# A change to a kernel

A Trainium2 kernel in raw Bass. Each change is traced through the code before it is run; then its result is given, and at the end why.

## The inputs

From the reference program:

~~~python
kernel_name = 'mk_macaron_d1_jaxref_r4_c60d41'
~~~

The reference program's inputs, by name, type and shape:

~~~text
L0_attn_x: float32 [16, 512, 256]
L0_attn_Wq: float32 [256, 256]
L0_attn_bq: float32 [256]
L0_attn_Wk: float32 [256, 256]
L0_attn_bk: float32 [256]
L0_attn_Wv: float32 [256, 256]
L0_attn_bv: float32 [256]
L0_attn_W0: float32 [256, 256]
L0_attn_b0: float32 [256]
L0_ffn_W_base: float32 [256, 256]
L0_ffn_b_base: float32 [256]
L0_ffn_W_enc: float32 [8, 256, 64]
L0_ffn_b_enc: float32 [8, 64]
L0_ffn_W_dec: float32 [8, 64, 256]
L0_ffn_b_dec: float32 [8, 256]
L0_ffn_W_down: float32 [8, 256, 64]
L0_ffn_b_down: float32 [8, 64]
L0_ffn_W_up: float32 [8, 64, 256]
L0_ffn_b_up: float32 [8, 256]
L0_ffn_connected_idx: int32 [8]
~~~

## The kernel

This version passes the check below. Parts that the changes do not touch are left out, as marked.

~~~python
from contextlib import ExitStack
import numpy as np
# ... lines 3 to 8 stand in the diff
ACT = mybir.ActivationFunctionType
AX = mybir.AxisListType
B, S, D = 16, 512, 256
H, HD = 16, 16
N, R = 8, 64
T = S // 128
C = D // 128
G = H // 4
NP = N // 2
# ... lines 18 to 23 left out
GT = D + 1 + R
CONST = dict(ident=128, half=N, less=N, cos=C * S, sin=C * S)
def constants():
    inv = (np.float32(1.0) / np.float32(10000.0) ** (np.arange(0, D, 2, dtype=np.float32) / np.float32(D)))
    ang = np.arange(S, dtype=np.float32)[:, None] * inv.astype(np.float32)[None, :]
    d = np.arange(D)
    cos = np.cos(ang)[:, d // 2].T.reshape(C, 128, S)
    sin = (np.sin(ang)[:, d // 2].T * np.where(d % 2, 1.0, -1.0)[:, None]).reshape(C, 128, S)
    n = np.arange(N)
    half = (np.arange(128)[:, None] // R == n[None, :] % 2)
    rows = [np.eye(128), half, np.tile(n - N, (128, 1)), *cos, *sin]
    return np.concatenate([r.astype(np.float32) for r in rows], axis=1)
class Batch:
    def __init__(self, number, odd):
        self.number, self.odd = number, odd % 2
    def __add__(self, d):
        return Batch(self.number + d, self.odd + d)
    def __sub__(self, d):
        return self + (-d)
def final(b):
# ... lines 44 to 49 stand in the diff
    def at(self, b, event):
        value = (b.number * self.per + event + 1) * self.unit
        return self.sem, max(value, 0) if isinstance(value, int) else value
QK = (("qk", 0, (15, 1)), ("ro1", 0, (16, 0)), ("ro2", 0, (17, 0)), ("ro3", 0, (18, 0)),
      ("ro1", 1, (17, 0)), ("ro2", 1, (18, 1)), ("ro3", 1, (19, 1)),
      ("qk", 2, (19, 0)), ("ro1", 2, (19, 1)), ("ro2", 2, (20, 1)), ("ro3", 2, (21, 1)),
      ("qk", 3, (20, 0)), ("ro1", 3, (20, 1)), ("ro2", 3, (22, 0)), ("ro3", 3, (23, 0)))
def schedule(do, i, now, old, new, load):
    p, n = i - 1, i + 1
    def step(name, *args):
        if name in do:
            do[name](*args)
    def dense(s, half):
        at = (s, half)
        if new and at == (16, 0): step("qk", n, 1)
        if now and half == 0 and s in (4, 8, 12, 16): step("mt", i, s // 4 - 1)
# ... lines 66 to 73 stand in the diff
            if at == (10, 0): step("zs", p, 1)
            for k, when in ((0, (13, 0)), (1, (14, 0)), (2, (16, 1)), (3, (17, 0))):
                if at == when:
                    step("gr", p, 1, k, 0)
                    step("gr", p, 1, k, 1)
            if at == (18, 0):
                step("cost", p, 1)
                step("pick", p, 1)
            if at == (21, 0): step("dn", p, 1)
        if new:
            if at == (0, 0): step("en", n, 0, 0)
            if at == (0, 1): step("en", n, 0, 1)
            if at == (1, 1): step("en", n, 0, 2)
            if at == (2, 0): step("en", n, 0, 3)
            if at == (2, 0): step("zs", n, 0)
            if at == (2, 1): step("gr", n, 0, 0, 0)
            if at == (3, 0): step("gr", n, 0, 0, 1)
            if at == (3, 1): step("gr", n, 0, 1, 0)
            if at == (4, 0):
                step("gr", n, 0, 1, 1)
# ... lines 94 to 101 stand in the diff
            if at == (11, 0): step("up", n, 0, 0)
            if at == (11, 1): step("st", n, 2, 0)
            if at == (12, 0): step("up", n, 0, 1)
            if at == (12, 1):
                step("st", n, 2, 1)
                step("rs", n, 2)
            if at == (13, 1):
                step("lx", n, 2, 0)
                step("lx", n, 2, 1)
            if at == (15, 0):
                step("tr", n, 2, 0)
                step("tr", n, 2, 1)
# ... lines 114 to 116 left out
        if old:
            if at == (1, 0): step("op", p, 1)
            if at == (1, 0): step("st", p, 1, 0)
            if at == (1, 1):
                step("st", p, 1, 1)
                step("rs", p, 1)
            if at == (3, 1): step("lx", p, 1, 0)
            if at == (4, 0): step("lx", p, 1, 1)
# ... lines 125 to 131 left out
        if old:
            if at == (22, 0): step("up", p, 1, 0)
            if at == (22, 1):
                step("up", p, 1, 1)
                step("store", p)
        if load:
            if at == (12, 1): step("load", i + 2)
            if at == (17, 0): step("st", i + 2, 0, 0)
            if at == (17, 1):
                step("st", i + 2, 0, 1)
                step("rs", i + 2, 0)
            if at == (18, 1):
                step("lx", i + 2, 0, 0)
                step("lx", i + 2, 0, 1)
        if at == (23, 0) and new:
            step("va", n, 0)
            step("va", n, 1)
        if at == (23, 1):
            if now: step("ot", i)
# ... lines 151 to 156 stand in the diff
                if 5 <= s < 21: step("s2", i, s - 5, half)
                if s < 16: step("s1", i, s, half)
                if s in (3, 7, 11, 15) and half: step("ms", i, s // 4)
                if 6 <= s < 22 and half == (s < 21): step("pv", i, s - 6)
            dense(s, half)
# ... lines 162 to 168 stand in the diff
    def one(i, number, odd):
        schedule(do, Batch(number, odd), now=0 <= i < B, old=1 <= i <= B, new=i + 1 < B, load=i + 2 < B)
    def known(i):
        one(i, i, i)
    for i in (-1, 0, 1):
        known(i)
    trips = (B - 4) // 2
# ... lines 176 to 178 left out
    for i in range(2 + 2 * trips, B + 1):
        known(i)
def macaron(nc, x_in, Wq, bq, Wk, bk, Wv, bv, W0, b0, W_base, b_base, W_enc, b_enc, W_dec, b_dec, W_down, b_down,
            W_up, b_up, connected_idx, const, out):
    with ExitStack() as ctx:
        def sb(name, shape, dt=F32):
            return ctx.enter_context(nc.sbuf_tensor(name, shape, dt))
        def sem(name):
# ... lines 187 to 194 stand in the diff
        bqk = sb("bqk", [128, 2, C])
        bd_t = sb("bd_t", [R, N])
        bd_sum = sb("bd_sum", [128, N])
        bdec = sb("bdec", [128, C, N])
        bv_bc, b0_bc = sb("bv_bc", [128, D]), sb("b0_bc", [128, D])
        be3 = sb("be3", [3, N * R], BF16)
        ones3 = sb("ones3", [3, 128], BF16)
        ones = sb("ones", [128, 128])
        cst = sb("cst", [128, sum(CONST.values())])
        ident_b = sb("ident_b", [128, 128], BF16)
        cidx = sb("cidx", [128, N])
        power = sb("power", [128, T, 1])
        ofs, v = 0, {}
        for name, width in CONST.items():
            v[name] = cst[:, ofs:ofs + width]
            ofs += width
        ident = v["ident"]
        xin = sb("xin", [128, T, D])
        x1 = [sb(f"x1_{o}", [128, T, D]) for o in range(2)]
# ... lines 214 to 222 stand in the diff
        loss = [sb(f"loss{f}", [128, N]) for f in range(2)]
        tiny = [sb(f"tiny{f}", [128, 4]) for f in range(2)]
# ... lines 225 to 234 stand in the diff
        stack = [[sb(f"stack{o}{a}", [KB + 2, H, S], BF16) for a in range(2)] for o in range(2)]
        va = sb("va", [128, T, H, 32])
        mx = sb("mx", [128, 2, 4 * T])
# ... lines 238 to 247 stand in the diff
        bank1, bank2, bank_o = ps[:, 0:2, :], ps[:, 2:4, :], ps[:, 4, :]
        late, early = ps[:, 5, :], [ps[:, 6, :], ps[:, 7, :]]
        def dense_bank(b, f, x):
            return late if f == 1 and not final(b) else early[x % 2]
        op_full = sig("op_full", 2)
        tr_full = [sig(f"tr_full{s}", C) for s in range(3)]
        en_full = [sig(f"en_full{f}", T) for f in range(2)]
        gr_full = [sig(f"gr_full{f}", NP) for f in range(2)]
# ... lines 256 to 260 left out
        mt_full = sig("mt_full", G)
        nt_full = sig("nt_full", T)
        ot_full = sig("ot_full", C)
        x_loaded = sig("x_loaded", 1, 16)
        stored = sig("stored", 1, 16)
        st_done = [sig(f"st_done{s}", T) for s in range(3)]
        mv_done = [sig(f"mv_done{s}", T) for s in range(3)]
# ... lines 268 to 273 stand in the diff
        z_step = [sig(f"z_step{f}", 5) for f in range(2)]
# ... lines 275 to 281 stand in the diff
        qb_done = sig("qb_done", 4)
        sh_done = sig("sh_done", 4)
        cos_done = sig("cos_done", 4)
        sin_done = sig("sin_done", 4)
        rope_done = sig("rope_done", 4)
        hi_done = sig("hi_done", 4)
        rest_done = sig("rest_done", 4)
        mi_done = sig("mi_done", 4)
        lo_done = sig("lo_done", 4)
# ... lines 291 to 303 left out
        rz_done = sig("rz_done", T)
        on_done = sig("on_done", T)
        oT_done = sig("oT_done", C)
        x2_done = sig("x2_done", 2)
        passed = sem("passed")
        s_first = sem("s_first")
        s_rest = sem("s_rest")
# ... lines 311 to 316 stand in the diff
        s_dec = sem("s_dec")
        s_ready = sem("s_ready")
        FIRST_LOADS, REST_LOADS = 8, 18
        block = ctx.enter_context(nc.Block())
        @block.sync
        def _(sp):
            x_view = x_in.rearrange("b (t p) d -> b p t d", p=128)
            o_view = out.rearrange("b (t p) d -> b p t d", p=128)
            def load(b):
                sp.wait_ge(*up_done[0].at(b - 1, 1))
                sp.dma_start(xin[:], x_view[b.number]).then_inc(x_loaded.sem, 16)
            def bring(signal, dst, src):
                sp.dma_start(dst, src).then_inc(signal, 16)
            enter(dict(load=load))
            with nc.allow_non_contiguous_dma(reason="small bias columns, once"):
                tables = CONST["ident"] + CONST["half"] + CONST["less"]
                bring(s_first, cst[:, 0:tables], const[:, 0:tables])
                bring(s_first, x1[0][0:1, 0:2, :],
                      b_enc.rearrange("(o a) r -> o a r", o=1).rearrange("o (a b) r -> o a (b r)", a=2))
# ... lines 336 to 342 stand in the diff
                for c in range(C):
                    bring(s_rest, wd_all[:, c], W_down[:, 128 * c:128 * c + 128, :].rearrange("n p r -> p n r"))
                    bring(s_rest, bqk[:, 0, c:c + 1], bq[128 * c:128 * c + 128].unsqueeze(1))
                    bring(s_rest, bqk[:, 1, c:c + 1], bk[128 * c:128 * c + 128].unsqueeze(1))
                bring(s_rest, wu_all[0:R], W_up.rearrange("n r d -> r n d"))
# ... lines 348 to 354 stand in the diff
                    bring(s_rest, w[:], a.rearrange("(c p) n -> p c n", p=128))
                bring(s_rest, bv_bc[:], bv.partition_broadcast(128))
                bring(s_rest, b0_bc[:], b0.partition_broadcast(128))
            def store(b):
                sp.wait_ge(*up_done[1].at(b, 1))
                sp.dma_start(o_view[b.number], x2[:]).then_inc(stored.sem, 16)
            def maxima(b, g):
# ... lines 362 to 365 left out
            def stack_up(b, k):
                sp.wait_ge(*lo_done.at(b, k))
# ... lines 368 to 370 left out
                for j, part in enumerate((Q_PARTS, K_PARTS)[k % 2]):
                    sp.dma_start(stack[b.odd][k % 2][HD * j:HD * j + HD, 8 * (k // 2):8 * (k // 2) + 8, :],
                                 scratch[b.odd][k][:, :, part, :].rearrange("h d n -> d h n")).then_inc(stacked[k].sem, 16)
            walk(sp, dict(load=load, store=store, mt=maxima, ro3=stack_up))
            sp.wait_ge(*stored.at(Batch(B - 1, 1), 0))
        @block.tensor
        def _(pe):
            def s1(b, hd, half):
# ... lines 379 to 393 left out
            def pv(b, n):
# ... lines 395 to 400 left out
                for a in range(4):
                    last = pe.matmul(bank_o[32 * a:32 * a + 32, :], va[:, t, 4 * g + a, :], pr[:, n % 2, a, :],
                                     start=(t == 0), stop=(t == T - 1))
                last.then_inc(pv_done.sem, 1)
            def maxima(b, g):
# ... lines 406 to 408 left out
                elif g == 1:
                    pe.wait_ge(*h_done[1].at(b - 1, 1))
                elif g == 2:
                    pe.wait_ge(*h_done[1].at(b - 1, T - 1))
                else:
                    pe.wait_ge(*r_done[1].at(b - 1, 1))
                pe.wait_ge(*mxl_done.at(b, g))
                pe.transpose(bank[0:32, 0:64].bitcast(BF16), mx2[:, g % 2, :, :].rearrange("p a b -> p (a b)"),
                             ident_b[:]).then_inc(mt_full.sem, 1)
            def transposed(b, s, c):
                bank = dense_bank(b, s, c)
                pe.wait_ge(*xn_done[s].at(b, T - 1))
                if s == 0:
                    pe.wait_ge(*va_done.at(b - 1, c))
# ... lines 423 to 428 stand in the diff
            def encode(b, f, t):
# ... lines 430 to 435 stand in the diff
                if f and t == 2 and not final(b):
# ... lines 437 to 444 stand in the diff
                late_f = f and not final(b)
                if part == 1:
                    pass
                elif p == 0:
                    pe.wait_ge(*h_done[f].at(b, T - 1))
                elif late_f or p >= 2:
                    pe.wait_ge(*r_done[f].at(b, p - (1 if late_f else 2)))
# ... lines 452 to 461 stand in the diff
                    last.then_inc(gr_full[f].sem, 1)
            def cost(b, f):
                bank = dense_bank(b, f, 0)
                pe.wait_ge(*z_step[f].at(b, 4))
                pe.wait_ge(*zm_done[f].at(b, 0))
                pe.matmul(bank[:, 0:N], ones[:], zt[f][:, 0, :], start=True, stop=False)
                pe.matmul(bank[:, 0:N], ones[:], z[f][:], start=False, stop=True).then_inc(cost_full[f].sem, 1)
            def down(b, f):
# ... lines 470 to 479 stand in the diff
                if half == 1:
                    pe.wait_ge(*(up_done[1].at(b, 0) if f and not final(b) else mid_done[f].at(b, 0)))
                elif f:
                    pe.wait_ge(*mid_done[1].at(b, 0))
# ... lines 484 to 493 stand in the diff
                if k == 0:
                    pe.wait_ge(*xT_done[2].at(b, C - 1))
                elif k >= 2:
# ... lines 497 to 503 stand in the diff
                pe.wait_ge(*qb_done.at(b, 2 + half))
# ... lines 505 to 511 stand in the diff
                bank = early[t % 2]
                if t >= 2:
                    pe.wait_ge(*on_done.at(b, t - 2))
                elif not final(b):
                    pe.wait_ge(*qb_done.at(b + 1, 2 + t))
                if t == 0:
                    pe.wait_ge(*raw_done.at(b, G - 1))
                for g in range(G):
                    last = pe.transpose(bank[:, 128 * g:128 * g + 128], raw[:, g, 128 * t:128 * t + 128], ident)
                last.then_inc(nt_full.sem, 1)
            def out_transposed(b):
                for c in range(C):
                    bank = early[c]
# ... lines 525 to 527 left out
                    for t in range(T):
                        last = pe.transpose(bank[:, 128 * t:128 * t + 128], on[:, t, 128 * c:128 * c + 128], ident)
                    last.then_inc(ot_full.sem, 1)
            def out_project(b, half):
                bank = late
                pe.wait_ge(*(x2_done.at(b, 0) if half else up_done[1].at(b - 1, 1)))
                if half == 0:
                    pe.wait_ge(*oT_done.at(b, C - 1))
                for t in range(2 * half, 2 * half + 2):
                    for c in range(C):
                        last = pe.matmul(bank[:, D * (t % 2):D * (t % 2) + D], oT[:, c, 128 * t:128 * t + 128],
                                         w_0[:, c, :], start=(c == 0), stop=(c == C - 1))
                last.then_inc(op_full.sem, 1)
# ... lines 541 to 547 stand in the diff
            last.then_inc(s_wt, 1)
            enter(do)
# ... lines 550 to 562 stand in the diff
            act.wait_ge(s_parts, 1)
            for n in range(3):
                act.dma_start(be3[n:n + 1, :], parts[0][0:1, n, :]).then_inc(s_row, 16)
            def s2(b, n, half):
                if half == 0:
                    act.wait_ge(*pv_done.at(b, n - 2))
                for a in range(2 * half, 2 * half + 2):
                    act.wait_ge(*s2_full.at(b, 4 * n + a))
                    act.activation(pr[:, n % 2, a, :], bank2[:, a % 2, :], ACT.Exp, scale=SCALE).then_inc(ex_done.sem, 1)
            def pv(b, n):
                g, t = divmod(n, T)
                if t == T - 1:
# ... lines 575 to 577 left out
                    act.copy(raw[:, g, :], bank_o).then_inc(raw_done.sem, 1)
            def maxima(b, g):
                bank = late
                act.wait_ge(*mt_full.at(b, g))
                act.wait_ge(*mq_done[g % 2].at(b, g // 2 - 1))
                act.copy(mT[:, g % 2, :], bank[0:32, 0:64].bitcast(BF16)).then_inc(mT_done.sem, 1)
            def transposed(b, s, c):
                if s < 2:
# ... lines 586 to 611 stand in the diff
                act.wait_ge(*lo_done.at(b, k - 2))
                if initial(b):
                    act.wait_ge(s_rest, 16 * REST_LOADS)
                act.activation(qb[k % 2][:], bank, ACT.Identity, bias=bqk[:, k % 2, k // 2:k // 2 + 1])\
                   .then_inc(qb_done.sem, 1)
            def high(b, k):
                act.wait_ge(*(put_done[k - 2].at(b, 0) if k >= 2 else put_done[k + 2].at(b - 1, 0)))
                act.wait_ge(*rope_done.at(b, k))
                act.copy(parts[k % 2][:, 0, :], qb[k % 2][:]).then_inc(hi_done.sem, 1)
            def middle(b, k):
                act.wait_ge(*rest_done.at(b, k))
                act.copy(parts[k % 2][:, 1, :], qb[k % 2][:]).then_inc(mi_done.sem, 1)
            def out_transposed(b):
                for c in range(C):
# ... lines 626 to 628 left out
                    act.copy(oT[:, c, :], early[c]).then_inc(oT_done.sem, 1)
            do = dict(s2=s2, pv=pv, mt=maxima, tr=transposed, en=encode, dn=down, qk=project,
                           ro2=high, ro3=middle, ot=out_transposed)
            enter(do)
            walk(act, do)
        @block.vector
        def _(dve):
            steps = [0]
            def link(ins):
                steps[0] += 1
                ins.then_inc(s_v, 1)
                dve.wait_ge(s_v, steps[0])
            def s1(b, hd, half):
# ... lines 642 to 645 left out
            def split_maxima(b, g):
# ... lines 647 to 650 left out
                dve.tensor_tensor(mx2[:, g % 2, 1, :], mx[:, g % 2, :], mx2[:, g % 2, 0, :], ALU.subtract)\
                   .then_inc(mxl_done.sem, 1)
            def statistics(b, s, half):
                src = (xin, x2, x1[b.odd])[s]
                dve.wait_ge(*(x_loaded.at(b, 0), x2_done.at(b, half), up_done[0].at(b, half))[s])
                for t in range(2 * half, 2 * half + 2):
                    dve.bn_stats(stats[s][:, t, :], src[:, t, :]).then_inc(st_done[s].sem, 1)
                for t in range(2 * half, 2 * half + 2):
                    dve.wait_ge(*st_done[s].at(b, t))
                    dve.sem_inc(passed, 1)
                    dve.bn_aggr(mv[s][:, t, :], stats[s][:, t, :]).then_inc(mv_done[s].sem, 1)
            def normalise(b, s, half):
                src = (xin, x2, x1[b.odd])[s]
                if half == 0:
                    if s == 2:
                        dve.wait_ge(*oT_done.at(b - 2, C - 1))
                    dve.wait_ge(*rs_done[s].at(b, 0))
# ... lines 668 to 673 stand in the diff
                if p == 0:
                    dve.wait_ge(*zm_done[f].at(b - 1, 0))
                bank = dense_bank(b, f, p)
                dve.wait_ge(*gr_full[f].at(b, p))
                dve.tensor_tensor_reduce(bank[:, 0:GT], bank[:, 0:GT], gram_w[:, p, :], 1.0, 0.0, ALU.mult, ALU.add,
                                         r[f][:, p:p + 1]).then_inc(r_done[f].sem, 1)
                if p == NP - 1:
                    dve.wait_ge(*r_done[f].at(b, NP - 1))
                    dve.tensor_tensor(z[f][:].rearrange("p (a e) -> p a e", e=2), r[f][:].unsqueeze(2).to_broadcast([128, NP, 2]),
                                      v["half"].rearrange("p (a e) -> p a e", e=2), ALU.mult).then_inc(zm_done[f].sem, 1)
            def cost(b, f):
                bank = dense_bank(b, f, 0)
                dve.wait_ge(*cost_full[f].at(b, 0))
                dve.tensor_copy(loss[f][:], bank[:, 0:N]).then_inc(loss_done[f].sem, 1)
            def choose(b, f):
                step, t = pick[f], tiny[f]
# ... lines 690 to 703 left out
            def up(b, f, half):
                bank = dense_bank(b, f, half)
# ... lines 706 to 708 left out
                dve.scalar_tensor_tensor(out=dst[:, q, :], in0=bank.rearrange("p (t d) -> p t d", d=D), scalar=0.5,
                                         in1=src[:, q, :], op0=ALU.mult, op1=ALU.add).then_inc(up_done[f].sem, 1)
            def values(b, half):
                if half == 0:
                    dve.wait_ge(*pv_done.at(b - 1, G * T - 1))
                bank = early[half]
                dve.wait_ge(*va_full.at(b, half))
                dve.tensor_tensor(va[:, 2 * half:2 * half + 2, :, 0:HD], bank.rearrange("p (t h d) -> p t h d", t=2, d=HD),
                                  bv_bc[:].rearrange("p (h d) -> p h d", d=HD).unsqueeze(1).to_broadcast([128, 2, H, HD]),
                                  ALU.add).then_inc(va_done.sem, 1)
            def swap(b, k):
                dve.wait_ge(*qb_done.at(b, k))
                dve.sem_inc(passed, 1)
                dve.stream_shuffle(qs[k % 2][:], qb[k % 2][:], [e ^ 1 for e in range(32)]).then_inc(sh_done.sem, 1)
                dve.wait_ge(*sh_done.at(b, k))
                dve.tensor_tensor(qs[k % 2][:], qs[k % 2][:], v["sin"][:, S * (k // 2):S * (k // 2) + S], ALU.mult).then_inc(sin_done.sem, 1)
            def low(b, k):
                dve.wait_ge(*mi_done.at(b, k))
                dve.tensor_tensor(parts[k % 2][:, 2, :], qb[k % 2][:], parts[k % 2][:, 1, :], ALU.subtract)\
                   .then_inc(lo_done.sem, 1)
            def natural(b, t):
# ... lines 730 to 732 left out
                rows = early[t % 2].rearrange("p (h e) -> p h e", e=32)
# ... lines 734 to 736 left out
                                  rz[:, t % 2, :].unsqueeze(2).to_broadcast([128, H, HD]), ALU.mult).then_inc(on_done.sem, 1)
            def out_project(b, half):
                if half == 0:
                    dve.wait_ge(*stored.at(b - 1, 0))
                    dve.wait_ge(*b0_done.at(b, 0))
                bank = late
                dve.wait_ge(*op_full.at(b, half))
# ... lines 744 to 750 stand in the diff
            link(dve.memset(ones[:], 1.0))
            link(dve.memset(ones3[:], 1.0))
# ... lines 753 to 759 stand in the diff
            link(dve.tensor_copy(parts[0][0:1, 1, :], be_rest))
# ... lines 761 to 774 stand in the diff
            link(dve.tensor_scalar(cidx[:], z[0][:], 0.0, float(N - 1), ALU.max, ALU.min))
            link(dve.tensor_scalar(gram_w[:, :, 0:D], w_dec, -2.0, None, ALU.mult))
            dve.wait_ge(s_wt, 2)
            for p in range(NP):
                for e in range(2):
                    q = slice(R * e, R * e + R)
                    dve.tensor_scalar(gram_w[q, p, D:D + 1], ps[q, 3, 10 * p + e:10 * p + e + 1], -1.0, None, ALU.mult)
                    dve.tensor_copy(gram_w[q, p, D + 1:GT], ps[q, 2, 128 * p + R * e:128 * p + R * e + R])
# ... lines 783 to 788 stand in the diff
        @block.gpsimd
        def _(pool):
            def deviations(b, s):
                pool.wait_ge(*mv_done[s].at(b, T - 1))
                pool.sem_inc(passed, 1)
                pool.tensor_scalar(rs[s][:], mv[s][:, :, 1:2], EPS, None, ALU.add).then_inc(eps_done[s].sem, 1)
                pool.wait_ge(*eps_done[s].at(b, 0))
                pool.tensor_tensor(rs[s][:], rs[s][:], power[:], ALU.pow).then_inc(rs_done[s].sem, 1)
            def bias_x1(b):
                pool.wait_ge(*xn_done[2].at(b, T - 1))
                x = x1[b.odd]
                pool.tensor_tensor(x[:], x[:], b0_bc[:].unsqueeze(1).to_broadcast([128, T, D]), ALU.add)\
                    .then_inc(b0_done.sem, 1)
            def rotate(b, k):
                q = qb[k % 2]
                pool.wait_ge(*sh_done.at(b, k))
                pool.tensor_tensor(q[:], q[:], v["cos"][:, S * (k // 2):S * (k // 2) + S], ALU.mult).then_inc(cos_done.sem, 1)
                pool.wait_ge(*cos_done.at(b, k))
                pool.wait_ge(*sin_done.at(b, k))
                pool.tensor_tensor(q[:], q[:], qs[k % 2][:], ALU.add).then_inc(rope_done.sem, 1)
            def rest(b, k):
                q = qb[k % 2]
                pool.wait_ge(*hi_done.at(b, k))
                pool.tensor_tensor(q[:], q[:], parts[k % 2][:, 0, :], ALU.subtract).then_inc(rest_done.sem, 1)
            def offsets(b, f):
                zs = z_step[f]
                pool.wait_ge(*loss_done[f].at(b - 1, 0))
                pool.wait_ge(*xT_done[f].at(b, C - 1))
                for c in range(C):
                    pool.sem_inc(passed, 1)
                    pool.tensor_scalar(zt[f][:, c, :], bdec[:, c, :], sx[f][:, c:c + 1], None, ALU.mult).then_inc(zs.sem, 1)
# ... lines 820 to 822 left out
                pool.tensor_tensor(zt[f][:, 0, :], zt[f][:, 0, :], bd_sum[:], ALU.add).then_inc(zs.sem, 1)
                pool.wait_ge(*zs.at(b, 3))
                pool.sem_inc(passed, 1)
                pool.tensor_scalar(zt[f][:, 0, :], zt[f][:, 0, :], sxx[f][:, 0:1], sxx[f][:, 1:2], ALU.add, ALU.add)\
                    .then_inc(zs.sem, 1)
            def choose(b, f):
                if initial(b):
# ... lines 830 to 852 stand in the diff
        "L0_attn_b0", "L0_ffn_W_base", "L0_ffn_b_base", "L0_ffn_W_enc", "L0_ffn_b_enc", "L0_ffn_W_dec", "L0_ffn_b_dec",
        "L0_ffn_W_down", "L0_ffn_b_down", "L0_ffn_W_up", "L0_ffn_b_up", "L0_ffn_connected_idx"]
def kernel(**inputs):
    import concourse.bacc as bacc
    from concourse.bass_utils import run_bass_kernel_spmd
    nc = bacc.Bacc("TRN2", target_bir_lowering=False, num_devices=1, dynamic_dma_scratch_size=1024)
    arrays, args = {}, []
# ... lines 860 to 863 left out
    args.append(nc.dram_tensor("out_0_dram", (B, S, D), F32, kind="ExternalOutput").ap())
# ... lines 865 to 867 left out
~~~

## The check

Each version is built for the chip and then run in the instruction-level simulator with its race detector on. The run must end, and the outputs must be finite and agree with the reference within bounds. A version can fail by a data race, a semaphore race, a deadlock, NaN or inf, wrong values, a read of memory that it has not written, or a refusal by the build. The simulator fills memory that was never written with NaN and refuses most reads of bytes that still belong to an earlier tile.

## Change 1, to the kernel above

~~~diff
--- before.py
+++ after.py
@@ -3,6 +3,7 @@
 import concourse.bass as bass
 from concourse import mybir
 F32 = mybir.dt.float32
+FR = mybir.dt.float32r
 BF16 = mybir.dt.bfloat16
 I32 = mybir.dt.int32
 ALU = mybir.AluOpType
@@ -44,6 +45,8 @@
     return isinstance(b.number, int) and b.number == B - 1
 def initial(b):
     return isinstance(b.number, int) and b.number == 0
+def at_most_last(b):
+    return Batch(B - 1, B - 1) if isinstance(b.number, int) and b.number > B - 1 else b
 class Signal:
     def __init__(self, sem, per, unit=1):
         self.sem, self.per, self.unit = sem, per, unit
@@ -66,8 +69,10 @@
         if old:
             if at == (0, 0): step("op", p, 0)
             if at == (5, 0): step("tr", p, 1, 0)
+            if at == (5, 1): step("tl", p, 1, 0)
             if at == (5, 1): step("tr", p, 1, 1)
-            if at == (6, 0): step("en", p, 1, 0)
+            if at == (6, 0): step("tl", p, 1, 1)
+            if at == (6, 1): step("en", p, 1, 0)
             if at == (7, 0): step("en", p, 1, 1)
             if at == (8, 1): step("en", p, 1, 2)
             if at == (9, 0): step("en", p, 1, 3)
@@ -94,8 +99,8 @@
                 step("gr", n, 0, 2, 0)
             if at == (4, 1): step("gr", n, 0, 2, 1)
             if at == (5, 0): step("gr", n, 0, 3, 0)
-            if at == (5, 1): step("gr", n, 0, 3, 1)
-            if at == (6, 1):
+            if at == (6, 0): step("gr", n, 0, 3, 1)
+            if at == (7, 0):
                 step("cost", n, 0)
                 step("pick", n, 0)
             if at == (10, 0): step("dn", n, 0)
@@ -151,6 +156,8 @@
             if load:
                 step("tr", i + 2, 0, 0)
                 step("tr", i + 2, 0, 1)
+                step("tl", i + 2, 0, 0)
+                step("tl", i + 2, 0, 1)
     for s in range(24):
         for half in (0, 1):
             if now:
@@ -162,7 +169,7 @@
 def enter(do):
     first = Batch(0, 0)
     for name, args in (("load", ()), ("st", (0, 0)), ("st", (0, 1)), ("rs", (0,)), ("lx", (0, 0)), ("lx", (0, 1)),
-                       ("tr", (0, 0)), ("tr", (0, 1))):
+                       ("tr", (0, 0)), ("tr", (0, 1)), ("tl", (0, 0)), ("tl", (0, 1))):
         if name in do:
             do[name](first, *args)
 def walk(engine, do):
@@ -187,8 +194,9 @@
             return ctx.enter_context(nc.semaphore(name))
         def sig(name, per, unit=1):
             return Signal(sem(name), per, unit)
-        w_q, w_k, w_v, w_0, w_b = (sb(n, [128, C, D]) for n in ("w_q", "w_k", "w_v", "w_0", "w_b"))
-        w_e = sb("w_e", [128, C, N, R])
+        w_q, w_k, w_v, w_0 = (sb(n, [128, C, D]) for n in ("w_q", "w_k", "w_v", "w_0"))
+        w_eh, w_el = (sb(n, [128, C, N, R], FR) for n in ("w_eh", "w_el"))
+        w_bh, w_bl = (sb(n, [128, C, D], FR) for n in ("w_bh", "w_bl"))
         wd_all = sb("wd_all", [128, C, N, R])
         wu_all = sb("wu_all", [R + 1, N, D])
         gram_w = sb("gram_w", [128, NP, GT])
@@ -214,9 +222,10 @@
         x2 = sb("x2", [128, T, D])
         xn = [sb(f"xn{s}", [128, T, D + 1 if s < 2 else D]) for s in range(2)]
         xn.append(sb("xn2", [128, T, D]))
-        xT = [sb(f"xT{s}", [128, C, S]) for s in range(3)]
+        xh, xl = ([sb(f"{n}{f}", [128, C, S], FR) for f in range(2)] for n in ("xh", "xl"))
+        xT = sb("xT", [128, C, S])
         stats, mv, rs = ([sb(f"{n}{s}", [128, T, w]) for s in range(3)] for n, w in (("st", 6), ("mv", 2), ("rs", 1)))
-        h = [sb(f"h{f}", [128, T, N * R]) for f in range(2)]
+        h = sb("h", [128, T, N * R])
         sx, sxx = ([sb(f"{n}{f}", [128, C]) for f in range(2)] for n in ("sx", "sxx"))
         r = [sb(f"r{f}", [128, NP]) for f in range(2)]
         z = [sb(f"z{f}", [128, N]) for f in range(2)]
@@ -225,10 +234,10 @@
         key = [sb(f"key{f}", [128, 2, N]) for f in range(2)]
         adapter = [sb(f"adapter{f}", [128, 1], I32) for f in range(2)]
         zt = [sb(f"zt{f}", [128, C, N]) for f in range(2)]
-        wd = [sb(f"wd{f}", [128, C, R]) for f in range(2)]
-        wu = [sb(f"wu{f}", [R + 1, D]) for f in range(2)]
+        wdh, wdl = (sb(n, [128, C, R], FR) for n in ("wdh", "wdl"))
+        wu = sb("wu", [R + 1, D])
         bdn = [sb(f"bdn{f}", [R, 1]) for f in range(2)]
-        mid = [sb(f"mid{f}", [R + 1, S]) for f in range(2)]
+        mid = sb("mid", [R + 1, S])
         qb = [sb(f"qb{k}", [128, S]) for k in range(2)]
         qs = [sb(f"qs{k}", [128, S]) for k in range(2)]
         parts = [sb(f"parts{k}", [128, 3, S], BF16) for k in range(2)]
@@ -238,10 +247,12 @@
         mx2 = sb("mx2", [128, 2, 2, 4 * T], BF16)
         mT = sb("mT", [2 * 4 * T, 2, 128], BF16)
         pr = sb("pr", [128, 2, 4, S])
+        w_e = pr[:, 0, 0:2, :].rearrange("p c (n r) -> p c n r", r=R)
+        w_b = pr[:, 0, 2, :].rearrange("p (c d) -> p c d", d=D)
         raw = sb("raw", [128, G, S])
         rz = sb("rz", [128, 2, H])
         on = xn[2]
-        oT = xT[2]
+        oT = xT
         scratch = [[nc.dram_tensor(f"scratch{o}{k}", [8, HD, 3, S], BF16, kind="Internal").ap() for k in range(4)]
                    for o in range(2)]
         ps = ctx.enter_context(nc.psum_tensor("ps", [128, 8, 512], F32))
@@ -268,6 +279,8 @@
         rs_done = [sig(f"rs_done{s}", 1) for s in range(3)]
         eps_done = [sig(f"eps_done{s}", 1) for s in range(3)]
         xn_done = [sig(f"xn_done{s}", T) for s in range(3)]
+        xh_done = [sig(f"xh_done{s}", C) for s in range(2)]
+        xl_done = [sig(f"xl_done{s}", C) for s in range(2)]
         xT_done = [sig(f"xT_done{s}", C) for s in range(3)]
         h_done = [sig(f"h_done{f}", T) for f in range(2)]
         r_done = [sig(f"r_done{f}", NP) for f in range(2)]
@@ -275,7 +288,7 @@
         zm_done = [sig(f"zm_done{f}", 1) for f in range(2)]
         loss_done = [sig(f"loss_done{f}", 1) for f in range(2)]
         pick = [sig(f"pick{f}", 6) for f in range(2)]
-        sel = [sig(f"sel{f}", 3) for f in range(2)]
+        sel = [sig(f"sel{f}", 4) for f in range(2)]
         mid_done = [sig(f"mid_done{f}", 1) for f in range(2)]
         up_done = [sig(f"up_done{f}", 2) for f in range(2)]
         b0_done = sig("b0_done", 1)
@@ -311,6 +324,7 @@
         s_const = sem("s_const")
         s_fill = sem("s_fill")
         s_row = sem("s_row")
+        s_split = sem("s_split")
         s_wt = sem("s_wt")
         s_v = sem("s_v")
         s_parts = sem("s_parts")
@@ -336,7 +350,7 @@
                 bring(s_first, cidx[:].bitcast(I32), connected_idx.partition_broadcast(128))
                 for c in range(C):
                     bring(s_first, bdec[:, c], b_dec[:, 128 * c:128 * c + 128].rearrange("n p -> p n"))
-                bring(s_first, h[1][:, 0:2, :].rearrange("p a (b c) -> p (a b) c", c=D),
+                bring(s_first, raw[:, 0:2, :].rearrange("p a (b c) -> p (a b) c", c=D),
                       W_dec.rearrange("(a b) r d -> (b r) a d", b=2))
                 for c in range(C):
                     bring(s_first, w_e[:, c], W_enc[:, 128 * c:128 * c + 128, :].rearrange("n p r -> p n r"))
@@ -348,7 +362,8 @@
                 bring(s_rest, wu_all[R:R + 1], b_up.unsqueeze(0))
                 bring(s_rest, x2[R:R + 1, 0, :], b_base.unsqueeze(0))
                 bring(s_rest, bd_t[:], b_down.rearrange("n r -> r n"))
-                for w, a in ((w_b, W_base), (w_q, Wq), (w_k, Wk)):
+                bring(s_rest, w_b, W_base.rearrange("(c p) n -> p c n", p=128))
+                for w, a in ((w_q, Wq), (w_k, Wk)):
                     bring(s_rest, w[:], a.rearrange("(c p) n -> p c n", p=128))
                 bring(s_rest, cst[:, tables:], const[:, tables:])
                 for w, a in ((w_v, Wv), (w_0, W0)):
@@ -423,6 +438,7 @@
                     pe.wait_ge(*oT_done.at(b - 2, c))
                 if s == 1 and c > 0 and not final(b):
                     pe.wait_ge(*xT_done[1].at(b, c - 1))
+                    pe.wait_ge(*xl_done[1].at(b, c - 1))
                 for t in range(T):
                     last = pe.transpose(bank[:, 128 * t:128 * t + 128], xn[s][:, t, 128 * c:128 * c + 128], ident)
                 last.then_inc(tr_full[s].sem, 1)
@@ -430,6 +446,7 @@
                 bank = dense_bank(b, f, t)
                 late_f = f and not final(b)
                 if t == 0:
+                    pe.wait_ge(*xl_done[f].at(b, C - 1))
                     pe.wait_ge(*xT_done[f].at(b, C - 1))
                 elif late_f or t >= 2:
                     pe.wait_ge(*h_done[f].at(b, t - (1 if late_f else 2)))
@@ -437,8 +454,9 @@
                     pe.wait_ge(*mT_done.at(b + 1, 1))
                 pe.matmul(bank, ones3[:], be3[:], start=True, stop=False)
                 for c in range(C):
-                    last = pe.matmul(bank, xT[f][:, c, 128 * t:128 * t + 128], w_e[:, c].rearrange("p n r -> p (n r)"),
-                                     start=False, stop=(c == C - 1))
+                    for x, w in ((xh, w_eh), (xh, w_el), (xl, w_eh)):
+                        last = pe.matmul(bank, x[f][:, c, 128 * t:128 * t + 128], w[:, c].rearrange("p n r -> p (n r)"),
+                                         start=False, stop=(c == C - 1 and x is xl))
                 last.then_inc(en_full[f].sem, 1)
             def gram(b, f, p, part):
                 bank = dense_bank(b, f, p)
@@ -452,10 +470,10 @@
                 if f and p == 2 and part == 0 and not final(b):
                     pe.wait_ge(*mT_done.at(b + 1, 3))
                 for t in range(2 * part, 2 * part + 2):
-                    pe.matmul(bank[:, 0:D + 1], h[f][:, t, 128 * p:128 * p + 128], xn[f][:, t, :],
+                    pe.matmul(bank[:, 0:D + 1], h[:, t, 128 * p:128 * p + 128], xn[f][:, t, :],
                               start=(t == 0), stop=(t == T - 1), skip_group_check=True)
                     for e in range(2):
-                        hh = h[f][:, t, 128 * p + R * e:128 * p + R * e + R]
+                        hh = h[:, t, 128 * p + R * e:128 * p + R * e + R]
                         last = pe.matmul(bank[R * e:R * e + R, D + 1:GT], hh, hh, start=False, stop=(t == T - 1),
                                          skip_group_check=True)
                 if part == 1:
@@ -470,10 +488,13 @@
                 bank = dense_bank(b, f, 1)
                 if initial(b):
                     pe.wait_ge(s_rest, 16 * REST_LOADS)
-                    pe.wait_ge(s_fill, 5)
-                pe.wait_ge(*sel[f].at(b, 2))
-                for c in range(C):
-                    last = pe.matmul(bank[0:R, :], wd[f][:, c, :], xT[f][:, c, :], start=(c == 0), stop=(c == C - 1))
+                    pe.wait_ge(s_fill, 4)
+                    pe.wait_ge(s_split, 2)
+                pe.wait_ge(*sel[f].at(b, 3))
+                for c in range(C):
+                    for w, x in ((wdh, xh), (wdl, xh), (wdh, xl)):
+                        last = pe.matmul(bank[0:R, :], w[:, c, :], x[f][:, c, :], start=(c == 0 and w is wdh and x is xh),
+                                         stop=(c == C - 1 and x is xl))
                 last.then_inc(dn_full[f].sem, 1)
             def up(b, f, half):
                 bank = dense_bank(b, f, half)
@@ -484,10 +505,11 @@
                 for t in range(2 * half, 2 * half + 2):
                     o = bank[:, D * (t % 2):D * (t % 2) + D]
                     for c in range(C):
-                        pe.matmul(o, xT[f][:, c, 128 * t:128 * t + 128], w_b[:, c, :], start=(c == 0), stop=False)
+                        for n, (x, w) in enumerate(((xh, w_bh), (xh, w_bl), (xl, w_bh))):
+                            pe.matmul(o, x[f][:, c, 128 * t:128 * t + 128], w[:, c, :], start=(c == 0 and n == 0), stop=False)
                     if t == 0 and f == 0:
                         pe.wait_ge(*mid_done[f].at(b, 0))
-                    last = pe.matmul(o, mid[f][:, 128 * t:128 * t + 128], wu[f][:], start=False, stop=True)
+                    last = pe.matmul(o, mid[:, 128 * t:128 * t + 128], wu[:], start=False, stop=True)
                 last.then_inc(up_full[f].sem, 1)
             def project(b, k):
                 bank = early[k % 2]
@@ -497,7 +519,7 @@
                     pe.wait_ge(*qb_done.at(b, k - 2))
                 w, m = (w_q, w_k)[k % 2], k // 2
                 for c in range(C):
-                    last = pe.matmul(bank, w[:, c, 128 * m:128 * m + 128], xT[2][:, c, :], start=(c == 0), stop=(c == C - 1))
+                    last = pe.matmul(bank, w[:, c, 128 * m:128 * m + 128], xT[:, c, :], start=(c == 0), stop=(c == C - 1))
                 last.then_inc(qk_full.sem, 1)
             def values(b, half):
                 bank = early[half]
@@ -505,7 +527,7 @@
                 pe.wait_ge(*on_done.at(b - 1, 2 + half))
                 for t in range(2 * half, 2 * half + 2):
                     for c in range(C):
-                        last = pe.matmul(bank[:, D * (t % 2):D * (t % 2) + D], xT[2][:, c, 128 * t:128 * t + 128],
+                        last = pe.matmul(bank[:, D * (t % 2):D * (t % 2) + D], xT[:, c, 128 * t:128 * t + 128],
                                          w_v[:, c, :], start=(c == 0), stop=(c == C - 1))
                 last.then_inc(va_full.sem, 1)
             def natural(b, t):
@@ -541,7 +563,7 @@
             do = dict(s1=s1, s2=s2, pv=pv, mt=maxima, tr=transposed, en=encode, gr=gram, cost=cost, dn=down,
                           up=up, qk=project, va=values, nt=natural, ot=out_transposed, op=out_project)
             pe.wait_ge(s_first, 16 * FIRST_LOADS)
-            w_dec = h[1][:, 0:2, :].rearrange("p a (b c) -> p (a b) c", c=D)
+            w_dec = raw[:, 0:2, :].rearrange("p a (b c) -> p (a b) c", c=D)
             for p in range(NP):
                 for c in range(C):
                     last = pe.transpose(ps[:, c, 128 * p:128 * p + 128], w_dec[:, p, 128 * c:128 * c + 128], ident)
@@ -550,13 +572,14 @@
             pe.wait_ge(s_dec, 1)
             for p in range(NP):
                 for c in range(C):
-                    w = h[1][:, 2 + c, 128 * p:128 * p + 128]
+                    w = raw[:, 2 + c, 128 * p:128 * p + 128]
                     pe.matmul(ps[:, 2, 128 * p:128 * p + 128], w, w, start=(c == 0), stop=(c == C - 1))
                 for c in range(C):
-                    w = h[1][:, 2 + c, 128 * p:128 * p + 128]
+                    w = raw[:, 2 + c, 128 * p:128 * p + 128]
                     last = pe.matmul(ps[:, 3, 8 * p:8 * p + N], w, bdec[:, c, :], start=(c == 0), stop=(c == C - 1))
             last.then_inc(s_wt, 1)
             pe.wait_ge(s_row, 48)
+            pe.wait_ge(s_split, 1)
             walk(pe, do)
         @block.scalar
         def _(act):
@@ -586,26 +609,34 @@
                     if c == 0:
                         act.wait_ge(*z_step[s].at(b - 1, 4))
                         act.wait_ge(*up_done[s].at(b - 1, 1))
+                        if s == 0:
+                            act.wait_ge(*r_done[0].at(b - 1, NP - 1))
+                            act.wait_ge(*r_done[1].at(b - 3, NP - 1))
+                        else:
+                            act.wait_ge(*lo_done.at(at_most_last(b + 1), 3))
                     bank = dense_bank(b, s, c)
+                    whole, squares = ((h[:, c, :], h[:, 2 + c, :]), (qb[c][:], qs[c][:]))[s]
                     act.wait_ge(*tr_full[s].at(b, c))
-                    act.activation(xT[s][:, c, :], bank, ACT.Identity, accum_out=sx[s][:, c:c + 1])
-                    act.activation(bank, bank, ACT.Square, accum_out=sxx[s][:, c:c + 1]).then_inc(xT_done[s].sem, 1)
+                    act.activation(whole, bank, ACT.Identity, accum_out=sx[s][:, c:c + 1])
+                    act.copy(xh[s][:, c, :], bank).then_inc(xh_done[s].sem, 1)
+                    act.activation(squares, bank, ACT.Square, accum_out=sxx[s][:, c:c + 1]).then_inc(xT_done[s].sem, 1)
                 else:
                     if c == 0:
                         act.wait_ge(*x2_done.at(b - 2, 1))
                     act.wait_ge(*tr_full[s].at(b, c))
-                    act.copy(xT[s][:, c, :], early[c]).then_inc(xT_done[s].sem, 1)
+                    act.copy(xT[:, c, :], early[c]).then_inc(xT_done[s].sem, 1)
             def encode(b, f, t):
-                if t == 0:
-                    act.wait_ge(*r_done[f].at(b - 1, NP - 1))
+                if t == 0 and f == 1:
+                    act.wait_ge(*r_done[1].at(b - 1, NP - 1))
+                    act.wait_ge(*r_done[0].at(at_most_last(b + 2), NP - 1))
                 bank = dense_bank(b, f, t)
                 act.wait_ge(*en_full[f].at(b, t))
-                act.activation(h[f][:, t, :], bank, ACT.Relu).then_inc(h_done[f].sem, 1)
+                act.activation(h[:, t, :], bank, ACT.Relu).then_inc(h_done[f].sem, 1)
             def down(b, f):
                 bank = dense_bank(b, f, 1)
                 act.wait_ge(*dn_full[f].at(b, 0))
                 act.wait_ge(*sel[f].at(b, 1))
-                act.activation(mid[f][0:R, :], bank[0:R, :], ACT.Relu, bias=bdn[f][:, 0:1]).then_inc(mid_done[f].sem, 1)
+                act.activation(mid[0:R, :], bank[0:R, :], ACT.Relu, bias=bdn[f][:, 0:1]).then_inc(mid_done[f].sem, 1)
             def project(b, k):
                 bank = early[k % 2]
                 act.wait_ge(*qk_full.at(b, k))
@@ -668,6 +699,10 @@
                 for t in range(2 * half, 2 * half + 2):
                     dve.tensor_scalar(xn[s][:, t, 0:D], src[:, t, :], mv[s][:, t, 0:1], rs[s][:, t, :],
                                       ALU.subtract, ALU.mult).then_inc(xn_done[s].sem, 1)
+            def low_part(b, s, c):
+                whole = (h[:, c, :], qb[c][:])[s]
+                dve.wait_ge(*xh_done[s].at(b, c))
+                dve.tensor_tensor(xl[s][:, c, :], whole, xh[s][:, c, :].bitcast(F32), ALU.subtract).then_inc(xl_done[s].sem, 1)
             def gram(b, f, p, part):
                 if part == 0:
                     return
@@ -744,7 +779,7 @@
                 q = slice(2 * half, 2 * half + 2)
                 dve.tensor_tensor(x2[:, q, :], bank.rearrange("p (t d) -> p t d", d=D), x1[b.odd][:, q, :], ALU.add)\
                    .then_inc(x2_done.sem, 1)
-            do = dict(s1=s1, ms=split_maxima, st=statistics, lx=normalise, gr=gram, cost=cost, pick=choose, up=up, va=values,
+            do = dict(s1=s1, ms=split_maxima, st=statistics, lx=normalise, tl=low_part, gr=gram, cost=cost, pick=choose, up=up, va=values,
                            ro1=swap, ro3=low, nt=natural,
                            op=out_project)
             dve.memset(power[:], -0.5).then_inc(s_const, 1)
@@ -753,7 +788,7 @@
             for o in range(2):
                 link(dve.memset(xn[o][:, :, D:D + 1], 1.0))
             dve.wait_ge(s_first, 16 * FIRST_LOADS)
-            w_dec = h[1][:, 0:2, :].rearrange("p a (b c) -> p (a b) c", c=D)
+            w_dec = raw[:, 0:2, :].rearrange("p a (b c) -> p (a b) c", c=D)
             be, be_rest = (x1[o][0:1, 0:2, :].rearrange("p a b -> p (a b)") for o in range(2))
             link(dve.tensor_copy(parts[0][0:1, 0, :], be))
             link(dve.tensor_tensor(be_rest, be, parts[0][0:1, 0, :], ALU.subtract))
@@ -761,14 +796,16 @@
             dve.tensor_tensor(parts[0][0:1, 2, :], be_rest, parts[0][0:1, 1, :], ALU.subtract).then_inc(s_parts, 1)
             link(dve.tensor_copy(ident_b[:], ident))
             enter(do)
+            link(dve.tensor_copy(w_eh[:], w_e))
+            dve.tensor_tensor(w_el[:], w_e, w_eh[:].bitcast(F32), ALU.subtract).then_inc(s_split, 1)
             link(dve.tensor_scalar(bdec[:], bdec[:], -2.0, None, ALU.mult))
             sq = key[0]
             link(dve.tensor_tensor(sq[:], bdec[:], bdec[:], ALU.mult))
             link(dve.tensor_tensor(bd_sum[:], sq[:, 0, :], sq[:, 1, :], ALU.add))
             link(dve.tensor_scalar(bd_sum[:], bd_sum[:], S / 4.0, None, ALU.mult))
             dve.wait_ge(s_wt, 1)
-            link(dve.tensor_copy(h[1][:, 2, :], ps[:, 0, :]))
-            dve.tensor_copy(h[1][:, 3, :], ps[:, 1, :]).then_inc(s_dec, 1)
+            link(dve.tensor_copy(raw[:, 2, :], ps[:, 0, :]))
+            dve.tensor_copy(raw[:, 3, :], ps[:, 1, :]).then_inc(s_dec, 1)
             link(dve.tensor_copy(z[0][:], cidx[:].bitcast(I32)))
             link(dve.tensor_scalar(z[1][:], z[0][:], 0.0, float(N), ALU.is_lt, ALU.mult))
             link(dve.tensor_tensor(z[0][:], z[0][:], z[1][:], ALU.add))
@@ -783,6 +820,8 @@
             link(dve.tensor_copy(power[:], power[:]))
             dve.tensor_copy(power[:], power[:]).then_inc(s_ready, 1)
             dve.wait_ge(s_rest, 16 * REST_LOADS)
+            link(dve.tensor_copy(w_bh[:], w_b))
+            dve.tensor_tensor(w_bl[:], w_b, w_bh[:].bitcast(F32), ALU.subtract).then_inc(s_split, 1)
             dve.tensor_tensor(wu_all[R:R + 1], wu_all[R:R + 1],
                               x2[R:R + 1, 0:1, :].to_broadcast([1, N, D]), ALU.add).then_inc(s_ready, 1)
             walk(dve, do)
@@ -830,23 +869,27 @@
                     pool.wait_ge(s_ready, 2)
                 pool.wait_ge(*pick[f].at(b, 5))
                 pool.wait_ge(*up_done[f].at(b - 1, 1))
+                pool.wait_ge(*(up_done[0].at(at_most_last(b + 2), 1) if f else up_done[1].at(b - 3, 1)))
                 pool.sem_inc(passed, 1)
                 n = pool.value_load(adapter[f][0:1, 0:1], min_val=0, max_val=N - 1)
-                pool.tensor_copy(wd[f][:], wd_all[:, :, bass.ds(n, 1), :].rearrange("p c o r -> p c (o r)"))\
-                    .then_inc(sel[f].sem, 1)
+                w = wd_all[:, :, bass.ds(n, 1), :].rearrange("p c o r -> p c (o r)")
+                pool.tensor_copy(wdh[:], w).then_inc(sel[f].sem, 1)
                 pool.tensor_copy(bdn[f][:], bd_t[:, bass.ds(n, 1)]).then_inc(sel[f].sem, 1)
-                pool.tensor_copy(wu[f][:], wu_all[:, bass.ds(n, 1), :].rearrange("p o d -> p (o d)")).then_inc(sel[f].sem, 1)
+                pool.wait_ge(*sel[f].at(b, 0))
+                pool.sem_inc(passed, 1)
+                pool.tensor_tensor(wdl[:], w, wdh[:].bitcast(F32), ALU.subtract).then_inc(sel[f].sem, 1)
+                pool.tensor_copy(wu[:], wu_all[:, bass.ds(n, 1), :].rearrange("p o d -> p (o d)")).then_inc(sel[f].sem, 1)
             do = dict(rs=deviations, b0=bias_x1, ro1=rotate, ro2=rest, zs=offsets, pick=choose)
             pool.wait_ge(s_const, 1)
             enter(do)
             pool.wait_ge(*rs_done[0].at(Batch(0, 0), 0))
+            pool.memset(mid[R:R + 1, :], 1.0).then_inc(s_fill, 1)
+            pool.wait_ge(s_fill, 1)
             for o in range(2):
-                pool.memset(mid[o][R:R + 1, :], 1.0).then_inc(s_fill, 1)
-                pool.wait_ge(s_fill, 2 * o + 1)
                 pool.memset(stack[o][1][KB:KB + 2, :, :], -1.0).then_inc(s_fill, 1)
-                pool.wait_ge(s_fill, 2 * o + 2)
+                pool.wait_ge(s_fill, o + 2)
             pool.memset(va[:, :, :, HD:2 * HD], 1.0).then_inc(s_fill, 1)
-            pool.wait_ge(s_fill, 5)
+            pool.wait_ge(s_fill, 4)
             pool.wait_ge(s_ready, 1)
             walk(pool, do)
 _INS = ["L0_attn_x", "L0_attn_Wq", "L0_attn_bq", "L0_attn_Wk", "L0_attn_bk", "L0_attn_Wv", "L0_attn_bv", "L0_attn_W0",
~~~

### Trace

1. Hunks in order.
   - `FR`, `at_most_last` (clamps an integer batch to 15).
   - Schedule: `tl` at (5,1), (6,0) and (23,1); `en p 1 0` moves to (6,1), `gr n 0 3 1` to (6,0), `cost`/`pick n 0` to (7,0). `enter` gains `tl`.
   - Buffers: `w_eh, w_el, w_bh, w_bl, xh, xl, wdh, wdl` in FR; single `h`, `xT`, `wu`, `mid`. `w_e`, `w_b` become views of `pr[:, 0]`; W_dec staging moves to `raw`.
   - Signals: `xh_done`, `xl_done`, `s_split`; `sel` has 4 events.
   - PE: three-product encode, down and up. ACT: `transposed` writes `whole`, `xh`, `squares`. DVE: `low_part` and weight splits. Pool: `choose` writes `wdh`, `bdn`, `wdl`, `wu`; four fills.

2. Is there space? Per partition, bytes:
   - four weights 8192, split weights 12288, `wd_all` 4096, `wu_all` 8192, `gram_w` 5136: 37904.
   - `bqk` to `bdec` 144, `bv_bc`/`b0_bc` 2048, `be3`/`ones3`/`ones` 1792, `cst` 8768, `ident_b`/`cidx`/`power` 304: 50960.
   - `xin`, `x1`, `x2` 16384; `xn` 12320; `xh`, `xl`, `xT` 20480; statistics 432; `h` 8192: 108768.
   - small per-f tensors 488; `wdh`, `wdl`, `wu`, `mid`, `bdn` 4104; `qb`, `qs` 8192; `parts` 6144; `stack` 65536; `va` 8192: about 201430.
   - `mx`, `mx2`, `mT` 768; `pr` 16384; `raw` 8192; `rz` 128: about 226900.
   Rounding small tensors to 32 bytes adds about 400, giving about 227300. The active size is 229376; less the 1024 of `dynamic_dma_scratch_size=1024` it is 228352. It fits by about 1 KiB, if the scratch takes those bytes per partition.

3. Are the prologue aliases safe? W_enc lands in `pr[:,0,0:2]` under `s_first`; DVE waits for 8 loads, then copies to `w_eh` through `link` and subtracts into `w_el`, which raises `s_split` to 1. PE waits for that before `walk`. W_base is among the 18 rest loads; DVE waits for all before `w_bh`/`w_bl` (`s_split` 2), and PE waits 2 in the first `down`. ACT overwrites `pr` only in `s2` of batch 0, behind PE scores that need the DVE walk and that first `down`. The reads are finished by then.

4. W_dec in `raw`: PE transposes rows 0:2, DVE fills rows 2 and 3 (`link`, then `s_dec`), PE multiplies and raises `s_wt`. ACT first writes `raw` at batch 0's pv, after all of it. `ps` banks 0 to 3 do not meet the early transposes in banks 6 and 7.

5. Can the prologue lock up? DVE now blocks in `enter` on `xh_done[0]`. That needs ACT's transposed read, PE's `tr_full[0]`, and `xn_done` from DVE's own earlier `lx`. PE enters after its first `s_wt`, before waiting on `s_dec`; `s_parts` precedes DVE's enter. Every producer stands ahead of its waiter.

6. Does the single `h` mix the two FFNs? In iteration i: encode (i+1,0) at s 0-2, gram through (6,0); encode (i-1,1) from (6,1), gram through (17,0); `tr(i+2,0)` at (23,1) writes `h[:, c]` and `h[:, 2+c]`.
   - ACT `encode` f=1 waits `r_done[0].at(b+2)` = i+1, value 4(i+2), which DVE raises at (6,0).
   - `tr(i+2,0)` waits `r_done[0]` of i+1 and `r_done[1]` of b-3 = i-1.
   - `encode` f=0 has no ACT wait of its own; PE waits both `xl_done[0].at(b,1)` and `xT_done[0].at(b,1)` before `en_full`, so the DVE reads of `whole` and the square writes are over.
   First trips: b=0 clamps to 0; `tr(1,0)` in i=-1 waits `r_done[0]` of batch 0, value 4, met at (6,0) of that iteration. Middle, i=7: encode (6,1) waits batch 8. Last: i=15 has b=14, 16 clamped to 15; i=16 has b=15, clamped to 15. Both were met in iteration 14.

7. Does borrowing `qb`/`qs` collide with rope? `tr(i-1,1)` waits `lo_done.at(i,3)`, value 4(i+1), raised at (23,0) of iteration i-1. That follows swap, rotate and rest for all four k. For i=16 the clamp gives batch 15, value 64. The next `project` write starts at (15,1), and ACT has by then waited `en_full[1]`, which PE raised after `xl_done[1]` and `xT_done[1]`. DVE's shuffle into `qs` waits `qb_done`, later again on ACT.

8. `xh`/`xl` reuse: ACT waits `up_done[s].at(b-1,1)`, after PE's encode, down and up. DVE reaches `xl` only through `xh_done`. `whole` has no increment, but the following copy does on ACT; the Trainium skill's PSUM page says the ScalarE queue is strict FIFO. The late bank is read only by ACT now, and PE waits `xT_done[1]` before the next transpose.

9. Cycle at (5,1)? PE's second transpose waits `xl_done[1].at(b,0)`. DVE's `tl p 1 0` stands ahead at (5,1), needing ACT's copy from (5,0). ACT's (6,1) wait needs DVE's gram at (6,0), fed by PE's gram at (6,0), ahead of PE's encode at (6,1). `mt` g=1 at (8,0) still follows encode t=1 at (7,0). No loop.

10. Shared `mid`, `wu`, `wdh`, `wdl`: Pool for f=0, b=i+1, waits `up_done[1].at(i-2,1)` from iteration i-1; for f=1, b=i-1, it waits `up_done[0].at(i+1,1)` from (12,0). Both also wait their own b-1. ACT writes `mid` after `sel` and `dn_full`. `sel` order is `wdh`, `bdn`, `wdl`, `wu`: ACT's event 1 is `bdn`, PE's event 3 covers all. Pool waits event 0 before reading `wdh`. Fills count 1, 2, 3, 4 against `s_fill, 4`.

11. Values and flags: in encode the bf16 matmul starts and `x is xl` at c=1 stops. Down starts once, at c=0 with `wdh, xh`. Up starts at n==0 and stops on `mid`. Hi·hi + hi·lo + lo·hi omits only lo·lo, a tiny term. All FR operands are written as FR by ACT, DVE or Pool, on SBUF for Pool. The Trainium skill does not say how float32r is rounded, so selection near a tie carries slight risk.

12. The forecast is a pass. The riskiest new access is ACT's f=1 write of shared `h` over the f=0 gram reads, closed by `act.wait_ge(*r_done[0].at(at_most_last(b + 2), NP - 1))`. Remaining risk lies in the small space margin and the builder's float32r rules.

Verdict before the run: it passes the check (chance of passing: 80 in 100).

### Result

The version passed the check.

## Why change 1 passed

A near version failed with a data race:

~~~text
PsumBankConflict: PSUM bank conflict (core 0): DVE READ(ps) and the earlier Activation READ(ps) both use PSUM bank 6, partitions 0-31, and nothing orders them: the earlier instruction is Activation instruction #6 and engine DVE is only synchronized with Activation instructions through #4.
Prior Instruction I-5222 : ACT Activation out=[dt.float32@h_set+512:[[2048, 128], [1, 512]], dt.float32@sx0_set:[[2, 128], [1, 1]]] in=[dt.float32@ps_set+3072:[[4096, 128], [1, 512]], 0, 1, 0] func=ActivationFunctionType.Identity  update:S[xT_done0]++1
[cut]
~~~

From that version to this one:

~~~diff
--- before.py
+++ after.py
@@ -616,9 +616,9 @@
                             act.wait_ge(*lo_done.at(at_most_last(b + 1), 3))
                     bank = dense_bank(b, s, c)
-                    spare = (h[:, 0, :], h[:, 1, :]) if s == 0 else (qb[0][:], qb[1][:])
+                    whole, squares = ((h[:, c, :], h[:, 2 + c, :]), (qb[c][:], qs[c][:]))[s]
                     act.wait_ge(*tr_full[s].at(b, c))
+                    act.activation(whole, bank, ACT.Identity, accum_out=sx[s][:, c:c + 1])
                     act.copy(xh[s][:, c, :], bank).then_inc(xh_done[s].sem, 1)
-                    act.activation(spare[0], bank, ACT.Square, accum_out=sxx[s][:, c:c + 1])
-                    act.activation(spare[1], bank, ACT.Identity, accum_out=sx[s][:, c:c + 1]).then_inc(xT_done[s].sem, 1)
+                    act.activation(squares, bank, ACT.Square, accum_out=sxx[s][:, c:c + 1]).then_inc(xT_done[s].sem, 1)
                 else:
                     if c == 0:
@@ -701,7 +701,7 @@
                                       ALU.subtract, ALU.mult).then_inc(xn_done[s].sem, 1)
             def low_part(b, s, c):
-                bank = dense_bank(b, s, c)
+                whole = (h[:, c, :], qb[c][:])[s]
                 dve.wait_ge(*xh_done[s].at(b, c))
-                dve.tensor_tensor(xl[s][:, c, :], bank, xh[s][:, c, :].bitcast(F32), ALU.subtract).then_inc(xl_done[s].sem, 1)
+                dve.tensor_tensor(xl[s][:, c, :], whole, xh[s][:, c, :].bitcast(F32), ALU.subtract).then_inc(xl_done[s].sem, 1)
             def gram(b, f, p, part):
                 if part == 0:
@@ -877,4 +877,5 @@
                 pool.tensor_copy(bdn[f][:], bd_t[:, bass.ds(n, 1)]).then_inc(sel[f].sem, 1)
                 pool.wait_ge(*sel[f].at(b, 0))
+                pool.sem_inc(passed, 1)
                 pool.tensor_tensor(wdl[:], w, wdh[:].bitcast(F32), ALU.subtract).then_inc(sel[f].sem, 1)
                 pool.tensor_copy(wu[:], wu_all[:, bass.ds(n, 1), :].rearrange("p o d -> p (o d)")).then_inc(sel[f].sem, 1)
~~~

The split is easiest to break where ACT and DVE both handle the freshly transposed tile. In the near version `low_part` subtracted from `bank`, a PSUM operand. ACT raised `xh_done` and then read the same bank twice more, for Square and Identity. DVE had waited only for the copy.

The message names that pair: ACT's Identity, Activation #6, reads `ps_set+3072`, and 3072 / 512 = bank 6, which is `early[0]`. Its output at `h_set+512` is the old `spare[1]`. DVE was ordered only through #4. That the DVE read is `low_part` at c = 0 is likely; the message does not name its instruction.

The passing version runs `act.activation(whole, bank, ACT.Identity, ...)` before the copy that raises `xh_done`. DVE then computes from `whole`, in `h` or `qb`, so it no longer reads the bank that Square still reads. `squares` has its own slice, `h[:, 2 + c, :]` or `qs[c]`, so Square does not overwrite `whole`.

The rule comes from the message. The Trainium skill's page "PSUM — Partial Sum Buffer" agrees: unordered ScalarE and VectorE reads of one bank and quadrant collide on trn2. The added `pool.sem_inc(passed, 1)` also differs, and no message shown bears on it.

The trace in hindsight. The forecast was right. Step 8 came nearest: it noted that `whole` precedes the copy that carries `xh_done`. It never weighed the ACT and DVE reads of `early[0]`, the bank in the message, and step 12 named shared `h` as the riskiest access instead.

Step 8 is false in "the late bank is read only by ACT now": DVE's `gram`, `cost`, `up` and `out_project` also read it; against the near version, only `low_part` stopped. Its FIFO citation gives queue order; that the copy's increment also covers `whole` is an inference, which the checker accepted.

The pass settles the 1 KiB space margin of step 2 and the FR operands of step 11. How float32r rounds on the chip stays open.

To carry over. When a second engine is given work on a PSUM tile in mid-chain, check every read of that bank that the first engine issues after the increment waited on, reads against reads included.
